# A change to a kernel

A Trainium2 kernel in raw Bass. Each change is traced through the code before it is run; then its result is given, and at the end why.

## The inputs

The reference program's inputs, by name, type and shape:

~~~text
x: float32 [4, 256, 256]
ctx_1024: float32 [4, 256, 128]
L0_attn_q_kernel: float32 [256, 2048]
L0_attn_k_kernel: float32 [256, 512]
L0_attn_v_kernel: float32 [256, 512]
L0_attn_out_kernel: float32 [2048, 256]
L0_xattn_Wq: float32 [128, 128]
L0_xattn_bq: float32 [128]
L0_xattn_Wk: float32 [128, 128]
L0_xattn_bk: float32 [128]
L0_ffn_shared_w1: float32 [2, 256, 176]
L0_ffn_shared_b1: float32 [2, 176]
L0_ffn_shared_w2: float32 [2, 176, 256]
L0_ffn_shared_b2: float32 [2, 256]
L0_ffn_routed_w1: float32 [16, 256, 176]
L0_ffn_routed_b1: float32 [16, 176]
L0_ffn_routed_w2: float32 [16, 176, 256]
L0_ffn_routed_b2: float32 [16, 256]
L0_ffn_centroids: float32 [16, 256]
L0_ffn_bias: float32 [16]
~~~

## The kernel

This version passes the check below. Parts that the changes do not touch are left out, as marked.

~~~python
from contextlib import ExitStack
import itertools
import numpy as np
import concourse.bass as bass
from concourse import mybir
F32 = mybir.dt.float32
F32R = mybir.dt.float32r
ALU = mybir.AluOpType
ACT = mybir.ActivationFunctionType
AX = mybir.AxisListType
P = 128
B, T, C = 4, 256, 256
KC = C // P
TT = T // P
NT = B * TT
H, HK, D = 16, 4, 128
G = H // HK
W = 128
SCALE = float(1.0 / np.sqrt(D))
MASKED = -1e30
CX = 128
CROSS = 2 * D + 64
NS, NR, KR, FF = 2, 16, 4, 176
NE = NS + NR
F = NE * FF
NC = -(-F // P)
LAST = F - (NC - 1) * P
UNGATED = NS * FF // P
TOP = NC - 1
UP_COLS = LAST + NR
DOWN_ROWS = LAST + NR + NS
NI = 2 * NC
AFTER = 3
EPS = 1e-5
THETA = 10000.0
N = B * T
HALF = 512
NEVER = -3e38
FAR = 3e38
I32 = mybir.dt.int32
RSQRT_BITS = 0x5F3759DF
NEWTON = 3
NEWTON_STEPS = 2 + 3 * NEWTON
SLOT_AT = {"q0": -1.5, "k0": -1.25, "q1": -0.75, "q2": -0.5, "q3": 1.75,
           "k1": 2.75, "q4": 4.75, "v1": 5.5, "v0": 6.5, "q5": 7.25, "q6": 7.75, "q7": 11,
           "n": 25.5, "m0": 26.5, "m1": 26.75, "y": 29.35}
WINDOW = -2.5
def in_window(at):
    w = int((at - WINDOW) // H)
    return w, at - H * w
SLOTS = sorted(SLOT_AT, key=lambda s: in_window(SLOT_AT[s])[1])
NSLOT = len(SLOTS)
LATE = [s for s in SLOTS if in_window(SLOT_AT[s])[0] == 1]
FILLS = [(turn, s) for turn in range(B + 1) for s in SLOTS if (turn if s in LATE else turn < B)]
ROPES = [s for s in SLOTS if s[0] in "kq"]
NROPE = len(ROPES)
HALVED = [s for s in ROPES if s != "q7"]
SPLITS = [s for s in SLOTS if s[0] == "v"]
NSPLIT = len(SPLITS)
LAST_M = [s for s in SLOTS if s[0] == "m"][-1]
LAST_V = [s for s in SLOTS if s[0] == "v"][-1]
RING = 2
AHEAD = RING
WORK_AT = {
    "pe": {"score": 0, "slot": 0, "turn": 3, "values0": 7.25, "values1": 9, "out0": 9.25,
           "out1": 11},
    "act": {"next x": 11.6, "slot": 0, "high": 1.2, "exp": 0.74, "probs_hi": 3, "heads_hi0": 7.25, "heads_hi1": 9.25,
            "normed 1": 25.2, "normed 2": 28.95},
    "dve": {"slot": 0, "top": -0.5, "recip": 0.74, "probs_lo": 3, "heads_lo0": 7.25, "heads_lo1": 9,
            "residual": 22.75, "moments 1": 23, "moments 2": 26.75},
    "pool": {"next x": 11.7, "slot": 0, "low": 0.35, "normalise": 0.5, "norm 1": 22.75, "norm 2": 26.75, "keep": 28.75},
}
LATER = {"act": {"y": -0.05}, "dve": {"n": -0.5, "m0": -0.75, "m1": -0.25, "y": -0.25}}
PIECE_NAMES = ["q0", "k", "q1", "q2", "v", "q3", "o0", "o1", "o2", "o3"]
PIECE_AT = dict(zip(PIECE_NAMES, (-2.1, -2.05, -2.0, 2.2, 2.3, 5.4, 6.6, 8.1, 10.1, 12.1)))
ONCE_AT = {
    "pe": {"cross 0": -2.6, "cross 1": -2.4, "energy 0": -2.3, "energy 1": -2.25,
           "attT 0": 1.1, "energy 2": 2.2, "attT 1": 2.6, "energy 3": 3.3, "attT 2": 6.0, "attT 3": 6.9},
    "act": {"cross 0": -2.6, "x": -2.5, "cross 1": -2.4, "e_exp 0": -0.98, "e_exp 1": -0.4, "attT 0": 1.3,
            "attT 1": 2.75, "e_exp 2": 3.1, "e_exp 3": 4.1, "attT 2": 6.2, "attT 3": 7.1},
    "dve": {"cross 0": -2.6, "cross 1": -2.4, "e_top 0": -1.3, "e_top 1": -0.9, "e_rsum 0": -0.85, "e_rsum 1": 0.55,
            "e_top 2": 2.6, "e_rsum 2": 3.3, "e_top 3": 3.55, "e_rsum 3": 4.3},
    "pool": {"x": -2.45, "e_norm 0": -0.85, "e_norm 1": 0.6, "e_norm 2": 3.3, "e_norm 3": 4.4},
}
def window_order(engine):
    events = []
    for work, lag in WORK_AT[engine].items():
        if work in ("high", "low"):
            events += [(SLOT_AT[s] + lag, work, s) for s in HALVED]
        elif work == "slot":
            events += [(SLOT_AT[s] + lag + LATER.get(engine, {}).get(s, 0), work, s) for s in SLOTS if engine != "pool" or s in ROPES]
        elif work in ("residual", "keep") or " " in work:
            events.append((lag, work, 0))
        elif work[-1] in "01":
# ... lines 95 to 98 left out
    assert all(window in (0, 1) for _, window, _, _ in turns), engine
    turns += [(at, "once", name, 0) for name, at in ONCE_AT[engine].items()]
    if engine in ("act", "dve"):
        turns += [(PIECE_AT[name], "once", "piece", PIECE_NAMES.index(name)) for name in PIECE_NAMES]
    return [(window, work, of) for _, window, work, of in sorted(turns, key=lambda e: e[0])]
def take_turn(engine, b, windows, doers):
    for window, work, of in window_order(engine):
        if window not in windows:
            continue
        if window == "once":
            doers["once"](work, of)
        else:
            doers[work](b - window, of)
def slot_count(b, s):
    turn = b + (s in LATE)
    if isinstance(turn, int):
        return FILLS.index((turn, s)) + 1
    return NSLOT * turn - len(LATE) + SLOTS.index(s) + 1
def freed_count(b, s):
    turn, n = b + (s in LATE), SLOTS.index(s)
    if isinstance(turn, int):
        before = [i for i, (_, other) in enumerate(FILLS[:slot_count(b, s) - 1]) if (n - SLOTS.index(other)) % 2 == 0]
        return before[-1] + 1 if before else 0
    return NSLOT * turn - len(LATE) + n - 1
def rope_count(b, s):
    return NROPE * b + ROPES.index(s) + 1
def halved_count(b, s):
    return len(HALVED) * b + HALVED.index(s) + 1
def split_count(b, s):
    return NSPLIT * b + SPLITS.index(s) + 1
def head_count(b, h):
    return H * b + h + 1 + AHEAD
def place(engine, name):
    return ORDER[engine].index(name) + 1
def pv_count(b, g, blk):
    return 2 * HK * b + 2 * g + blk + 2
def half_of(i):
    return divmod(i, NC)
def rows_of(i):
    return LAST if i % NC == TOP else P
def up_cols(c):
    return UP_COLS if c == TOP else P
def down_rows(c):
    return DOWN_ROWS if c == TOP else P
def is_top(i):
    return i % NC == TOP
def nth_up(i):
    return i - i // NC
def step_of(u):
    return u + u // (NC - 1)
NU = 2 * (NC - 1)
def split_place(c):
    return 1 if c == TOP else c + 2
def gate_count(i):
    h, c = half_of(i)
    return h * (NC - UNGATED) + c - UNGATED + 1
def gate_parts(i):
    c = i % NC
    parts, row, end = [], max(c * P, NS * FF), c * P + rows_of(i)
    while row < end:
        expert = row // FF
        stop = min(end, (expert + 1) * FF)
        parts.append((expert - NS, row - c * P, stop - c * P))
        row = stop
    return parts
def down_count(i):
    return i + 1 - (i >= NC)
NORM_TILES = ((0, 4), (4, 6), (6, 7), (7, 8))
NORM_ORDER = [("stats", 0), ("var", 0), ("shift", 0), ("stats", 1), ("var", 1), ("stats", 2), ("shift", 1),
              ("var", 2), ("stats", 3), ("var", 3), ("shift", 2), ("shift", 3)]
STORED_BY_ACT = 6
BY_DVE = (0, 1, 7)
BY_ACT = (2, 3, 4, 5, 6)
def final_count(work, g):
    count = 0
    for w, n in NORM_ORDER:
        a, z = NORM_TILES[n]
        count += {"stats": z - a, "var": z - a, "shift": 2 if n < len(NORM_TILES) - 1 else 1}[w]
        if (w, n) == (work, g):
            return count
def gates_loaded(i):
    return 16 * sum(len(gate_parts(j)) for j in range(i % 3, i + 1, 3) if j % NC >= UNGATED)
def rope_tables():
    fraction = np.arange(0, D, 2, dtype=np.float32) / np.float32(D)
    timescale = np.float32(THETA) ** fraction
    angle = np.arange(T, dtype=np.float32)[:, None] / timescale[None, :]
    cos, sin = np.cos(angle).T, np.sin(angle).T
    cos_t = np.concatenate([cos, cos], 0)
    sin_t = np.concatenate([-sin, sin], 0)
    return cos_t, sin_t
def window_mask():
    p, j = np.arange(W)[:, None], np.arange(2 * W)[None, :]
    return np.where((j >= p) & (j <= p + W), np.float32(0), np.float32(MASKED)).astype(np.float32)
def decoder_layer(nc, x, xt, cross_0, cross_1, pieces, w1, w2, small, tables_c, ident_c, out, gates_d):
    es = ExitStack()
    with es:
        def sb(name, shape, dt=F32, where=es):
            return where.enter_context(nc.sbuf_tensor(name, shape, dt))
        def sem(name):
            return es.enter_context(nc.semaphore(name))
        bank = [es.enter_context(nc.psum_tensor(f"bank{i}", [P, HALF], F32)) for i in range(8)]
# ... lines 200 to 213 left out
        q_lo = sb("q_lo", [P, 4, 2, W], F32R)
# ... lines 215 to 225 left out
        HT = NT // 2
        SC = NR + 4
# ... lines 228 to 251 left out
        q_hi = sb("q_hi", [P, 4, 2, W], F32R, att)
        by_sin = swapped
        queryT = sb("queryT", [P, 4, 2, T], F32, att)
        keyT = sb("keyT", [P, HK, T], F32, att)
# ... lines 256 to 280 left out
        k_hi, k_lo = ([t[:, :, b * T:(b + 1) * T] for b in (B - 2, B - 1)] for t in (x2T_hi, x2T_lo))
# ... lines 282 to 290 left out
        EARLY = 9
# ... lines 292 to 302 left out
        GATE_ROWS = slice(LAST, LAST + NR + NS)
# ... lines 304 to 308 left out
        high_done, low_done = sem("high_done"), sem("low_done")
# ... lines 310 to 337 left out
        def heads4(t, j):
            return t[:, :, j * HALF:(j + 1) * HALF]
# ... lines 340 to 343 left out
        PIECES = [by_name[name] for name in PIECE_NAMES]
        def piece_low(e, name):
            e.wait_ge(w_lo, PIECE_NAMES.index(name) + 1)
        def stage_view(n):
            return stage[:, n % 4, :].rearrange("p (k n) -> p k n", k=PIECES[n][2])
        def place_of(c):
            n = split_place(c) - 1
            return (w_early, n) if n < EARLY else (w_late, n - EARLY)
        def w1_hi(c, k):
            t, at = place_of(c)
            return t[:, at, k * P:k * P + up_cols(c)]
        def w1_hi_both(c):
            t, at = place_of(c)
            return t[:, at, 0:KC * P].rearrange("p (k f) -> p k f", k=KC)[:, :, 0:up_cols(c)]
        def w2_hi(c):
            t, at = place_of(c)
            return t[0:down_rows(c), at, KC * P:KC * P + C]
        def w1_part(w, c, k=None):
            cols = slice(c * P, c * P + up_cols(c))
            return w[:, :, cols] if k is None else w[:, k, cols]
        def w2_part(w, c):
            return w[0:down_rows(c), c, :]
        W_CHUNKS = ((0, UNGATED), (UNGATED, 8), (8, 16), (16, TOP), (TOP, NC))
        def w_group(c):
            return [g for g, (a, z) in enumerate(W_CHUNKS) if a <= c < z][0]
# ... lines 369 to 372 left out
        Y_PLACE = [(6, 0), (6, 1), (7, 0), (7, 1), (0, 0), (0, 1), (1, 0), (5, 0)]
        def y_tile(t):
            b, half = Y_PLACE[t]
            return bank[b][:, half * C:(half + 1) * C]
        def starts_bank(t):
            return Y_PLACE[t][1] == 0
        def second_queries(j):
            return queryT[:, j % 4, :, W:2 * W]
        def hid_of(i):
            h, c = half_of(i)
            return top_hid[h][0:DOWN_ROWS, :] if c == TOP else hid[:, nth_up(i) % 2, :]
        def is_last(b, g, blk):
            return isinstance(b, int) and b == B - 1 and g == HK - 1 and blk == 1
        def pv_of(b, g, blk):
            return prob_bank[1] if is_last(b, g, blk) else pv_bank
        E_BANK = [6, 7, 6, 7]
# ... lines 389 to 405 left out
            def load_next_x(b):
                sp.wait_ge(x_done, b + 1)
                sp.dma_start(xraw[:].rearrange("p k t -> p (k t)"),
                             xt[bass.ds(b + 1, 1)].rearrange("a p n -> p (a n)")).then_inc(ld_xt, 16)
# ... lines 410 to 421 left out
            def store_gates(h):
                sp.wait_ge(gatesT_done, h + 1)
                sp.dma_start(gates_d[h], top_hid[h][LAST:LAST + NR, :]).then_inc(gates_out, 16)
                sp.wait_ge(gates_out, 16 * (h + 1))
            def load_gates(i):
                for expert, a, z in gate_parts(i):
                    sp.dma_start(gate_rows[a:z, i % 3, :],
                                 gates_d[i // NC, expert:expert + 1, :].broadcast_to((z - a, HALF))).then_inc(ld_gates[i % 3], 16)
            def store_x(t):
                if t in BY_DVE:
                    sp.wait_ge(x3_by_dve, BY_DVE.index(t) + 1)
                else:
                    sp.wait_ge(x3_by_act, BY_ACT.index(t) + 1)
                sp.dma_start(out_v[:, t, :], res[:, t, :]).then_inc(stored, 16)
# ... lines 436 to 455 left out
        def _(e):
            def keep_busy(n):
                for _ in range(n):
                    nc.tensor.matmul(bank[2][:], idle_rows[:, 0:P], idle_rows[:, 0:HALF], start=True, stop=True)
            def three(o, sh, sl, mh, ml, first, last, **kw):
                nc.tensor.matmul(o, sh, mh, start=first, stop=False, **kw)
                nc.tensor.matmul(o, sh, ml, start=False, stop=False, **kw)
                return nc.tensor.matmul(o, sl, mh, start=False, stop=last, **kw)
            def up_top(h):
                e.wait_ge(w1_done, split_place(TOP))
                e.wait_ge(emptied, slot_count(2 * h + 1 if h else 2, "y"))
                if h == 1:
                    e.wait_ge(oT_done, pv_count(B - 1, HK - 1, 1))
                cols = slice(h * HALF, (h + 1) * HALF)
                for k in range(KC):
                    mm = three(top_bank[h][0:UP_COLS, :], w1_hi(TOP, k), w1_part(w1_lo, TOP, k),
                               x2T_hi[:, k, cols], x2T_lo[:, k, cols], k == 0, k == KC - 1)
                mm.then_inc(top_up_done, 1)
            def turn_logits(h):
                e.wait_ge(logits_out, h + 1)
                rows = slice(LAST, LAST + NR)
                for t in range(HT):
                    mm = nc.tensor.transpose(logits[:, t * NR:(t + 1) * NR], top_hid[h][rows, t * P:(t + 1) * P],
                                             ident[rows, rows])
                mm.then_inc(routed, 1)
            def turn_gates(h):
                e.wait_ge(gates_done, h + 1)
                for t in range(HT):
                    own = gates[:, h, t * (NR + NS):t * (NR + NS) + DOWN_ROWS]
                    mm = nc.tensor.transpose(gates_bank[0:DOWN_ROWS, t * P:(t + 1) * P], own, ident[:])
                mm.then_inc(gates_turned, 1)
# ... lines 487 to 522 left out
            def down_pair(i, u):
                return down_tiles(i, (2 * u, 2 * u + 1))
            def down_tiles(i, tiles):
                h, c = half_of(i)
                n, r = down_rows(c), i % 3
                for t in tiles:
                    tok = slice(t * P, (t + 1) * P)
                    mm = three(y_tile(HT * h + t), hid_hi[0:n, r, tok], hid_lo[0:n, r, tok], w2_hi(c), w2_part(w2_lo, c),
                               c == 0 and starts_bank(HT * h + t), c == NC - 1, skip_group_check=True)
                    if c == NC - 1:
                        mm.then_inc(y_tile_done, 1)
                return mm
            def slot(b, s):
                n, kind, j = SLOTS.index(s), s[0], int(s[1:] or 0)
                o = proj_bank[n % 2]
                if not (isinstance(b, int) and freed_count(b, s) == 0):
                    e.wait_ge(emptied, freed_count(b, s))
                if kind in "ny":
# ... lines 541 to 560 left out
                    e.wait_ge(x_done, b + 1)
                    for a in range(2):
                        for k in range(KC):
                            f = slice((2 * j + a) * D, (2 * j + a + 1) * D)
                            mm = three(o[:, a * T:(a + 1) * T], wh[:, k, f], wl[:, k, f],
                                       xT_hi[:, k, :], xT_lo[:, k, :], k == 0, k == KC - 1)
                mm.then_inc(projected, 1)
            def score(b, h):
                s = h // 2
                needed = max((f"q{s}", f"k{h // 8}"), key=ROPES.index)
                e.wait_ge(rope_add, rope_count(b, needed))
                e.wait_ge(score_read, head_count(b, h - 2))
                q = queryT[:, s % 4, h % 2, :]
                o = score_bank[h % 2]
                nc.tensor.matmul(o[:, 0:W], q[:, 0:W], keyT[:, h // G, 0:W], start=True, stop=True)
                if h >= H - 2 or isinstance(b, int) and b == 0:
                    mm = nc.tensor.matmul(o[:, W:3 * W], q[:, W:2 * W], keyT[:, h // G, :], start=True, stop=True)
                else:
                    e.wait_ge(low_done, halved_count(b, needed))
                    mm = three(o[:, W:3 * W], q_hi[:, s % 4, h % 2, :], q_lo[:, s % 4, h % 2, :],
                               k_hi[h // 8][:, h // G % 2, :], k_lo[h // 8][:, h // G % 2, :], True, True)
                mm.then_inc(scored, 1)
            def turn(b, h):
                if isinstance(b, int) and b == 0 and h == 0:
                    e.wait_ge(ld_ident, 16)
                e.wait_ge(norm_done, head_count(b, h))
                e.wait_ge(pT_done, head_count(b, h - 2))
                for k in range(3):
                    mm = nc.tensor.transpose(prob_bank[h % 2][:, k * W:(k + 1) * W],
                                             nprobs[:, h % RING, k * W:(k + 1) * W], ident[:])
                mm.then_inc(turned, 1)
            def values(b, g, blk):
                e.wait_ge(pT_done, head_count(b, G * g + G - 1))
                e.wait_ge(emptied, slot_count(b, LAST_V))
                if isinstance(b, int) and b == 0 and g == 0 and blk == 0:
                    after("act", "attT 2")
                if not is_last(b, g, blk):
                    e.wait_ge(oT_done, pv_count(b, g, blk) - 1)
                f = slice(g * D, (g + 1) * D)
# ... lines 600 to 607 left out
            def project_out(b, g, blk):
                if isinstance(b, int) and b == 0 and g == 0 and blk == 0:
                    after("act", "attT 3")
                if g == 0 and blk == 0:
                    e.wait_ge(res_done, b + 1)
                piece_low(e, f"o{g}")
                e.wait_ge(oT_done, pv_count(b, g, blk))
                for a in range(G):
                    q = slice(a * W, (a + 1) * W)
                    mm = three(attn_bank[:, blk * C:(blk + 1) * C], oT_hi[:, blk, q], oT_lo[:, blk, q],
                               wo_hi[:, G * g + a, :], wo_lo[:, G * g + a, :],
                               g == 0 and blk == 0 and a == 0, g == HK - 1 and a == G - 1,
                               skip_group_check=True)
                if g == HK - 1 and blk == 1:
                    mm.then_inc(attn_done, 1)
            n = [0]
            def step(mm, name):
                assert ORDER["pe"][n[0]] == name, (ORDER["pe"][n[0]], name)
                n[0] += 1
                mm.then_inc(pe, 1)
            def after(engine, name):
                e.wait_ge({'act': act, 'dve': dve}[engine], place(engine, name))
            def once(work, of):
                if work[:-2] == "cross":
                    h = int(work[-1])
# ... lines 633 to 716 left out
        def _(e):
            def piece(n):
                e.wait_ge(ld_stage[n % 4], 16 * (n // 4 + 1))
                nc.scalar.copy(PIECES[n][0], stage_view(n)).then_inc(w_hi, 1)
            def split(c):
                if c == TOP:
                    e.wait_ge(rope_add, NROPE * B)
                    e.wait_ge(projected, max(slot_count(B - 1, s) for s in SLOTS if s[0] in "kqv"))
                if split_place(c) - 1 == EARLY:
                    e.wait_ge(pv_done, pv_count(B - 1, HK - 1, 1))
                g = w_group(c)
                e.wait_ge(ld_w[g], 32)
                nc.scalar.copy(w1_hi_both(c), w1_part(w1_raw, c)).then_inc(w1_hi_done, 1)
                nc.scalar.copy(w2_hi(c), w2_part(w2_raw, c)).then_inc(w2_hi_done, 1)
            def relu(i):
                u = nth_up(i)
                e.wait_ge(z_done, u + 1)
                if u >= 2:
                    e.wait_ge(hid_done, step_of(u - 2) + 1)
                nc.scalar.activation(hid[:, u % 2, :], z_bank[u % 3][:], ACT.Relu,
                                     bias=b1_cols[:, i % NC:i % NC + 1]).then_inc(relu_done, 1)
            def top_out(h):
                e.wait_ge(top_up_done, h + 1)
                nc.scalar.copy(top_hid[h][LAST:UP_COLS, :], top_bank[h][LAST:UP_COLS, :]).then_inc(logits_out, 1)
                nc.scalar.activation(top_hid[h][0:LAST, :], top_bank[h][0:LAST, :], ACT.Relu,
                                     bias=b1_cols[0:LAST, TOP:NC]).then_inc(top_relu_done, 1)
            def hid_high(i):
                h, c = half_of(i)
                if is_top(i):
                    e.wait_ge(gatesT_done, h + 1)
                    e.wait_ge(gated, gate_count(i))
                elif c < UNGATED:
                    e.wait_ge(relu_done, nth_up(i) + 1)
                else:
                    e.wait_ge(gated, gate_count(i))
                if i >= 3:
                    e.wait_ge(y_done, down_count(i - 3))
                nc.scalar.copy(hid_hi[0:down_rows(c), i % 3, :], hid_of(i)).then_inc(hid_hi_done, 1)
            def score_exp(h):
                e.wait_ge(routed, h + 1)
                nc.scalar.activation(sig[:].rearrange("p t r -> p (t r)"), logits, ACT.Exp, scale=-1.0).then_inc(score_exp_done, 1)
            def final_std(g):
                a, o = NORM_TILES[g]
                e.wait_ge(eps_set, 1)
                e.wait_ge(final, final_count("var", g))
                nc.scalar.activation(ln_std[:, a:o], ln_mv[:, a:o, 1:2].rearrange("p t a -> p (t a)"), ACT.Sqrt,
                                     bias=ln_eps[:, 0:1]).then_inc(std_done, 1)
            def final_scale(g, tiles):
                e.wait_ge(final, final_count("shift", g))
                for t in tiles:
                    if t in BY_ACT:
                        nc.scalar.activation(res[:, t, :], y_tile(t), ACT.Identity, bias=ln_shift[:, t:t + 1],
                                             scale=ln_rstd[:, t:t + 1]).then_inc(x3_by_act, 1)
            def split_x(b):
                e.wait_ge(ld_xt, 16 * (b + 1))
                nc.scalar.copy(xT_hi[:], xraw[:]).then_inc(x_hi_done, 1)
            def slot(b, s):
                n, kind, j = SLOTS.index(s), s[0], int(s[1:] or 0)
                if kind in "nm":
# ... lines 776 to 778 left out
                if kind == "y":
                    e.wait_ge(w_lo, len(PIECES))
                    e.sem_inc(act_passed, 1)
                    nc.scalar.copy(x2T_hi[:, :, bass.ds(b * T, T)],
# ... lines 783 to 785 left out
                else:
# ... lines 787 to 791 left out
                    nc.scalar.copy(swapped[half:D, r % 2, :], o[0:half, :]).then_inc(swap_done, 1)
            def high(b, s):
                if isinstance(b, int) and b == 0:
                    return
                j = int(s[1])
                e.wait_ge(rope_add, rope_count(b, s))
                if s[0] == "k":
                    e.wait_ge(w_lo, len(PIECES))
                    ins = nc.scalar.copy(k_hi[j], keyT[:, 2 * j:2 * j + 2, :])
                else:
                    ins = nc.scalar.copy(q_hi[:, j % 4, :, :], second_queries(j))
                ins.then_inc(high_done, 1)
            def softmax_exp(b, h):
                u, w = h % 2, h % RING
                e.wait_ge(score_read, head_count(b, h))
                e.wait_ge(norm_done, head_count(b, h - RING))
                nc.scalar.activation(probs[:, w, 0:W], scores[:, u, 0:W], ACT.Exp, bias=ntop[:, u, 0:1],
                                     scale=-1.0, accum_out=psums[:, w, 0:1])
                nc.scalar.activation(probs[:, w, W:3 * W], scores[:, u, W:3 * W], ACT.Exp, bias=ntop[:, u, 1:2],
                                     scale=-1.0, accum_out=psums[:, w, 1:2]).then_inc(exp_done, 1)
            def normed(b, which):
                m = 2 * b + which
                e.wait_ge(newton_done, NEWTON_STEPS * (m + 1))
                e.sem_inc(act_passed, 1)
                for t in range(TT):
                    ins = nc.scalar.activation(xln[:, t, :], xln[:, t, :], ACT.Identity, bias=newton[:, 2, t:t + 1],
                                               scale=newton[:, 0, t:t + 1])
                ins.then_inc(ln_done, 1)
            def probs_hi(b, h):
                e.wait_ge(turned, head_count(b, h))
                nc.scalar.copy(pT_hi[:, (h // G) % 2, :, h % G, :],
                               prob_bank[h % 2][:, 0:3 * W].rearrange("p (k q) -> p k q", k=3)).then_inc(pT_hi_done, 1)
            def heads_hi(b, g, blk):
                e.wait_ge(pv_done, pv_count(b, g, blk))
                nc.scalar.copy(oT_hi[:, blk, :], pv_of(b, g, blk)[:]).then_inc(oT_hi_done, 1)
            n = [0]
            def step(ins, name):
                assert ORDER["act"][n[0]] == name, (ORDER["act"][n[0]], name)
                n[0] += 1
                ins.then_inc(act, 1)
            def after(name):
                e.wait_ge(pe, place("pe", name))
            def after_dve(name):
                e.wait_ge(dve, place("dve", name))
            def once(work, of):
                if work == "x":
                    split_x(0)
# ... lines 839 to 926 left out
            final_scale(2, [6])
            e.wait_ge(x3_by_act, len(BY_ACT))
            e.dma_start(out_v[:, STORED_BY_ACT, :], res[:, STORED_BY_ACT, :]).then_inc(stored, 16)
        @block.vector
        def _(e):
            low = lambda o, full, hi: nc.vector.tensor_tensor(o, full, hi.bitcast(F32), ALU.subtract)
            def piece(n):
                e.wait_ge(w_hi, n + 1)
                low(PIECES[n][1], stage_view(n), PIECES[n][0]).then_inc(w_lo, 1)
            def gate(i):
                if i % NC < UNGATED:
                    return
                if is_top(i):
                    e.wait_ge(top_relu_done, half_of(i)[0] + 1)
                else:
                    e.wait_ge(relu_done, nth_up(i) + 1)
                e.wait_ge(ld_gates[i % 3], gates_loaded(i))
                rows = slice(gate_parts(i)[0][1], rows_of(i))
                own = hid_of(i)[rows, :]
                nc.vector.tensor_tensor(own, own, gate_rows[rows, i % 3, :], ALU.mult).then_inc(gated, 1)
            def hid_low(i):
                n = down_rows(i % NC)
                e.wait_ge(hid_hi_done, i + 1)
                low(hid_lo[0:n, i % 3, :], hid_of(i), hid_hi[0:n, i % 3, :]).then_inc(hid_done, 1)
            def twice(h, u):
                e.wait_ge(y_done, down_count(NC * h + u))
                e.wait_ge(kept, 2 * h + 2)
                t = HT * h + 2 * u
                if not starts_bank(t + 1):
                    pair = bank[Y_PLACE[t][0]][:]
                    ins = nc.vector.scalar_tensor_tensor(pair, res[:, t:t + 2, :].rearrange("p t c -> p (t c)"), 2.0, pair,
                                                         ALU.mult, ALU.add)
                else:
                    for v in (t, t + 1):
                        ins = nc.vector.scalar_tensor_tensor(y_tile(v), res[:, v, :], 2.0, y_tile(v), ALU.mult, ALU.add)
                ins.then_inc(twice_done, 1)
            g = [0]
            def gating_step(ins):
                g[0] += 1
                ins.then_inc(gating, 1)
            def gating_settled():
                e.wait_ge(gating, g[0])
            def sigmoid(h):
                e.wait_ge(score_exp_done, h + 1)
                gating_step(nc.vector.tensor_scalar(sig[:], sig[:], 1.0, None, ALU.add))
                gating_settled()
                gating_step(nc.vector.reciprocal(sig[:], sig[:]))
                gating_settled()
                gating_step(nc.vector.tensor_tensor(choice[:, :, 0:NR], sig[:],
                                                    gbias_sb.rearrange("p (a r) -> p a r", a=1).broadcast_to((P, HT, NR)), ALU.add))
            def best_four():
                gating_settled()
                for t in range(HT):
                    ins = nc.vector.max(best[:, t, :], choice[:, t, 0:NR])
                gating_step(ins)
                gating_settled()
                gating_step(nc.vector.memset(best[:, :, KR:8], NEVER))
                gating_settled()
                for t in range(HT):
                    ins = nc.vector.match_replace(taken[:, t, :], best[:, t, :], choice[:, t, :], -NEVER)
                gating_step(ins)
# ... lines 988 to 1002 left out
            def copy_gates(h):
                e.wait_ge(gates_turned, h + 1)
                if h == 0:
                    e.wait_ge(rope_add, NROPE * B)
                nc.vector.tensor_copy(top_hid[h][GATE_ROWS, :], gates_bank[GATE_ROWS, :]).then_inc(gatesT_done, 1)
            def slot(b, s):
                n, kind, j = SLOTS.index(s), s[0], int(s[1:] or 0)
                o = proj_bank[n % 2]
                if kind == "y":
                    e.wait_ge(x2_hi_done, b + 1)
                    tokens = bass.ds(b * T, T)
                    low(x2T_lo[:, :, tokens], o[:].rearrange("p (k t) -> p k t", k=KC), x2T_hi[:, :, tokens]).then_inc(emptied, 1)
                    return
                if kind == "n":
# ... lines 1017 to 1023 left out
                if kind == "v":
                    e.wait_ge(split_hi, split_count(b, s))
                    low(v_lo[:, j, :], o[:], v_hi[:, j, :]).then_inc(emptied, 1)
                    return
                r = ROPES.index(s)
                if isinstance(b, int) and b == 0 and r == 0:
                    e.wait_ge(ld_tables, 16)
                e.wait_ge(swap_done, rope_count(b, s))
                if not (isinstance(b, int) and b == 0 and r < 2):
                    e.wait_ge(rope_add, rope_count(b, s) - 2)
                two = lambda a: a.rearrange("p (a t) -> p a t", a=2)
                both = lambda a: a.rearrange("p (a t) -> p a t", a=1).broadcast_to((P, 2, T))
                nc.vector.tensor_tensor(two(by_cos[:, r % 2, :]), two(o[:]), both(cos_t), ALU.mult).then_inc(emptied, 1)
                nc.vector.tensor_tensor(two(by_sin[:, r % 2, :]), two(swapped[:, r % 2, :]), both(sin_t),
                                        ALU.mult).then_inc(rope_mul, 1)
            def mask_and_top(b, h):
                u = h % 2
                e.wait_ge(scored, H * b + h + 1)
                e.wait_ge(exp_done, head_count(b, h - 2))
                e.sem_inc(dve_passed, 1)
                o = score_bank[u]
                nc.vector.tensor_tensor_reduce(scores[:, u, 0:W], o[:, 0:W], mask[:, W:2 * W], -SCALE, FAR,
                                               ALU.add, ALU.min, ntop[:, u, 0:1])
                nc.vector.tensor_tensor_reduce(scores[:, u, W:3 * W], o[:, W:3 * W], mask, -SCALE, FAR,
                                               ALU.add, ALU.min, ntop[:, u, 1:2]).then_inc(score_read, 1)
            def recip(b, h):
                e.wait_ge(exp_done, head_count(b, h))
                nc.vector.reciprocal(rsums[:, h % RING, :], psums[:, h % RING, :]).then_inc(rsum_done, 1)
            def probs_lo(b, h):
                e.wait_ge(pT_hi_done, head_count(b, h))
                g = (h // G) % 2
                low(pT_lo[:, g, :, h % G, :], prob_bank[h % 2][:, 0:3 * W].rearrange("p (k q) -> p k q", k=3),
                    pT_hi[:, g, :, h % G, :]).then_inc(pT_done, 1)
            def heads_lo(b, g, blk):
                e.wait_ge(oT_hi_done, pv_count(b, g, blk))
                low(oT_lo[:, blk, :], pv_of(b, g, blk)[:], oT_hi[:, blk, :]).then_inc(oT_done, 1)
            def residual(b, _):
                e.wait_ge(attn_done, b + 1)
                if not (isinstance(b, int) and b == 0):
                    e.wait_ge(projected, slot_count(b - 1, "y"))
                    e.wait_ge(kept, b)
                nc.vector.tensor_tensor(xln[:], attn_bank[:].rearrange("p (t c) -> p t c", t=TT),
                                        res[:, bass.ds(b * TT, TT), :], ALU.add).then_inc(res_done, 1)
            def moments_of(b, which):
                m = 2 * b + which
                if which == 0:
                    e.wait_ge(res_done, b + 2)
                else:
                    e.wait_ge(emptied, slot_count(b, LAST_M))
                e.sem_inc(dve_passed, 1)
                for t in range(TT):
                    ins = nc.vector.bn_stats(bn[:, t, :], xln[:, t, :])
                ins.then_inc(stats_done, 1)
                e.wait_ge(stats_done, m + 1)
                if which or not (isinstance(b, int) and b == 0):
                    e.wait_ge(ln_done, m)
                e.sem_inc(dve_passed, 1)
                for t in range(TT):
                    ins = nc.vector.bn_aggr(moments[:, t, :], bn[:, t, :])
                ins.then_inc(aggr_done, 1)
                e.wait_ge(aggr_done, m + 1)
                var = moments[:, :, 1:2].rearrange("p t a -> p (t a)")
                nc.vector.tensor_scalar(var_eps[:], var, EPS, 1.0, ALU.add, ALU.mult)
                nc.vector.tensor_scalar(negated[:, 1, :], moments[:, :, 0:1].rearrange("p t a -> p (t a)"), -1.0, None, ALU.mult)
                nc.vector.tensor_scalar(negated[:, 0, :], var, EPS, -0.5, ALU.add, ALU.mult).then_inc(moments_done, 1)
            n = [0]
            def step(ins, name):
                assert ORDER["dve"][n[0]] == name, (ORDER["dve"][n[0]], name)
                n[0] += 1
                ins.then_inc(dve, 1)
            def after(name):
                e.wait_ge(pe, place("pe", name))
            def after_act(name):
                e.wait_ge(act, place("act", name))
            def once(work, of):
                if work == "piece":
                    piece(of)
                elif work[:-2] == "cross":
                    h = int(work[-1])
                    after(f"xp 1 {h}")
                    step(nc.vector.tensor_scalar(xkT[:, h * HALF:(h + 1) * HALF], bank[6 + h][:], xb_cols[:, 1:2], None,
                                                 ALU.add), f"xkT {h}")
                elif work[:-2] == "e_top":
                    c = int(work[-1])
                    after(f"energy {c}")
                    step(nc.vector.tensor_reduce(e_ntop[:, c, :], bank[E_BANK[c]][:].rearrange("p (t s) -> p t s", t=TT),
                                                 AX.X, ALU.max, negate=True), work)
                else:
                    c = int(work[-1])
                    after_act(f"e_exp {c}")
                    step(nc.vector.reciprocal(e_rsum[:, c, :], e_sum[:, c, :]), work)
            for s in (score_read, rsum_done, pT_done):
                e.sem_inc(s, AHEAD)
            for s in (oT_done, res_done):
                e.sem_inc(s, 1)
            doers = {"slot": slot, "top": mask_and_top, "recip": recip, "probs_lo": probs_lo, "once": once,
                     "heads_lo0": lambda b, g: heads_lo(b, g, 0), "heads_lo1": lambda b, g: heads_lo(b, g, 1),
                     "residual": residual, "moments 1": lambda b, _: moments_of(b, 0),
                     "moments 2": lambda b, _: moments_of(b, 1)}
            nc.vector.memset(idle_rows[:, 0:HALF], 1.0).then_inc(idle_set, 1)
            nc.vector.memset(choice[:, :, NR:SC], NEVER)
            nc.vector.memset(ln_eps[:], EPS).then_inc(eps_set, 1)
            nc.vector.memset(gates[:], 1.0)
            take_turn("dve", 0, (0, "once"), doers)
            e.wait_ge(ld_res, 16)
            with e.Fori(1, B) as b:
                take_turn("dve", b, (0, 1), doers)
            f = [0]
            def final_step(ins):
                f[0] += 1
                ins.then_inc(final, 1)
            def final_stats(g):
                a, o = NORM_TILES[g]
                for t in range(a, o):
                    if t < 6:
                        e.wait_ge(y_tile_done, t - t % 2 + 2)
                    else:
                        e.wait_ge(y_tile_done, t + 1)
                    final_step(nc.vector.bn_stats(ln_stats[:, t, :], y_tile(t)))
                assert f[0] == final_count("stats", g)
            def final_var(g):
                a, o = NORM_TILES[g]
                e.wait_ge(final, final_count("stats", g))
                for t in range(a, o):
                    final_step(nc.vector.bn_aggr(ln_mv[:, t, :], ln_stats[:, t, :]))
                assert f[0] == final_count("var", g)
            def final_shift(g):
                a, o = NORM_TILES[g]
                e.wait_ge(std_done, g + 1)
                final_step(nc.vector.reciprocal(ln_rstd[:, a:o], ln_std[:, a:o]))
                e.wait_ge(final, f[0])
                if g < len(NORM_TILES) - 1:
                    final_step(nc.vector.scalar_tensor_tensor(ln_shift[:, a:o], ln_mv[:, a:o, 0:1].rearrange("p t a -> p (t a)"), -1.0,
                                                              ln_rstd[:, a:o], ALU.mult, ALU.mult))
                assert f[0] == final_count("shift", g)
            def final_norm(g):
                a, o = NORM_TILES[g]
                for t in range(a, o):
                    if t in BY_DVE:
                        nc.vector.tensor_scalar(res[:, t, :], y_tile(t), ln_mv[:, t, 0:1], ln_rstd[:, t:t + 1],
                                                ALU.subtract, ALU.mult).then_inc(x3_by_dve, 1)
            z = B - 1
            e.wait_ge(projected, max(slot_count(z, s) for s in SLOTS if s[0] in "kqv"))
# ... lines 1167 to 1189 left out
            for u in range(2, NU):
# ... lines 1191 to 1202 left out
                if i == 7:
                    slot(z, "m0")
                    slot(z, "m1")
                    moments_of(z, 1)
                if i == 11:
                    slot(z, "y")
                if i == 15:
                    sigmoid(1)
# ... lines 1211 to 1231 left out
            final_stats(3)
            final_var(3)
            final_shift(2)
            final_shift(3)
            final_norm(3)
        @block.gpsimd
        def _(e):
            def slot(b, s):
                if s[0] not in "kq":
                    return
                r, j = ROPES.index(s), int(s[1])
                o = keyT[:, 2 * j:2 * j + 2, :] if s[0] == "k" else queryT[:, j % 4, :, :]
                e.wait_ge(rope_mul, rope_count(b, s))
                nc.gpsimd.tensor_tensor(o.rearrange("p a t -> p (a t)"), by_cos[:, r % 2, :], by_sin[:, r % 2, :],
                                        ALU.add).then_inc(rope_add, 1)
            def low_parts(b, s):
                if isinstance(b, int) and b == 0:
                    return
                j = int(s[1])
                e.wait_ge(high_done, halved_count(b, s))
                if s[0] == "k":
                    ins = nc.gpsimd.tensor_tensor(k_lo[j], keyT[:, 2 * j:2 * j + 2, :], k_hi[j].bitcast(F32), ALU.subtract)
                else:
                    ins = nc.gpsimd.tensor_tensor(q_lo[:, j % 4, :, :], second_queries(j), q_hi[:, j % 4, :, :].bitcast(F32), ALU.subtract)
                ins.then_inc(low_done, 1)
            def normalise(b, h):
                u = h % RING
                e.wait_ge(rsum_done, head_count(b, h))
                e.wait_ge(turned, head_count(b, h - RING))
                e.sem_inc(pool_passed, 1)
                nc.gpsimd.tensor_scalar(nprobs[:, u, 0:W], probs[:, u, 0:W], rsums[:, u, 0:1], 1.0, ALU.mult, ALU.mult)
                nc.gpsimd.tensor_scalar(nprobs[:, u, W:3 * W], probs[:, u, W:3 * W], rsums[:, u, 1:2], 1.0,
                                        ALU.mult, ALU.mult).then_inc(norm_done, 1)
            def up_low(c):
                e.wait_ge(w1_hi_done, split_place(c))
                nc.gpsimd.tensor_tensor(w1_part(w1_lo, c), w1_part(w1_raw, c), w1_hi_both(c).bitcast(F32),
                                        ALU.subtract).then_inc(w1_done, 1)
            def down_low(c):
                e.wait_ge(w2_hi_done, split_place(c))
                nc.gpsimd.tensor_tensor(w2_part(w2_lo, c), w2_part(w2_raw, c), w2_hi(c).bitcast(F32),
                                        ALU.subtract).then_inc(w2_done, 1)
            def split_low(c):
                up_low(c)
                down_low(c)
            def keep(b, _):
                e.wait_ge(ln_done, 2 * b + 2)
                e.sem_inc(pool_passed, 1)
                nc.gpsimd.tensor_copy(res[:, bass.ds(b * TT, TT), :], xln[:]).then_inc(kept, 1)
            def layer_norm(b, which):
                m = 2 * b + which
                done = [0]
                def settled(ins):
                    done[0] += 1
                    ins.then_inc(newton_done, 1)
                    e.wait_ge(newton_done, NEWTON_STEPS * m + done[0])
                e.wait_ge(moments_done, m + 1)
                e.sem_inc(pool_passed, 1)
                y = newton[:, 0, :]
                by_root = lambda a, n: a.rearrange("p (a t) -> p a t", a=1).broadcast_to((P, n, TT))
                settled(nc.gpsimd.tensor_scalar(y.bitcast(I32), var_eps[:].bitcast(I32), -0.5, float(RSQRT_BITS),
                                                ALU.mult, ALU.add))
                settled(nc.gpsimd.tensor_tensor(newton[:, 1:3, :], negated[:], by_root(y, 2), ALU.mult))
                for _ in range(NEWTON):
                    settled(nc.gpsimd.tensor_tensor(factor[:], y, newton[:, 1, :], ALU.mult))
                    e.sem_inc(pool_passed, 1)
                    settled(nc.gpsimd.tensor_scalar(factor[:], factor[:], 1.5, 1.0, ALU.add, ALU.mult))
                    settled(nc.gpsimd.tensor_tensor(newton[:], newton[:], by_root(factor[:], 3), ALU.mult))
                assert done[0] == NEWTON_STEPS
            def x_low(b):
                e.wait_ge(x_hi_done, b + 1)
                nc.gpsimd.tensor_tensor(xT_lo[:], xraw[:], xT_hi[:].bitcast(F32), ALU.subtract).then_inc(x_done, 1)
            def once(work, of):
                if work == "x":
                    x_low(0)
                    return
                c = int(work[-1])
                e.wait_ge(dve, place("dve", f"e_rsum {c}"))
                for t in range(TT):
                    ins = nc.gpsimd.tensor_scalar(e_exp[:, c, t, :], e_exp[:, c, t, :], e_rsum[:, c, t:t + 1], 1.0,
                                                  ALU.mult, ALU.mult)
                ins.then_inc(e_normed, 1)
            for s in (norm_done, turned):
                e.sem_inc(s, AHEAD)
            e.sem_inc(low_done, len(HALVED))
            doers = {"next x": lambda b, _: x_low(b + 1), "once": once, "slot": slot, "low": low_parts, "normalise": normalise, "keep": keep, "norm 1": lambda b, _: layer_norm(b, 0),
                     "norm 2": lambda b, _: layer_norm(b, 1)}
            take_turn("pool", 0, (0, "once"), doers)
            with e.Fori(1, B - 1) as b:
                take_turn("pool", b, (0, 1), doers)
            take_turn("pool", B - 1, (0, 1), dict(doers, **{"next x": lambda b, _: None}))
            z = B - 1
            up_low(TOP)
            normalise(z, 13)
            normalise(z, 14)
            normalise(z, 15)
            down_low(TOP)
            for c in range(6):
                split_low(c)
            layer_norm(z, 0)
            for c in range(6, 11):
                split_low(c)
            layer_norm(z, 1)
            for c in range(11, 13):
                split_low(c)
            keep(z, 0)
            for c in range(13, TOP):
                split_low(c)
def once_order(engine, steps):
    return [n for w in sorted(ONCE_AT[engine], key=ONCE_AT[engine].get) for n in steps.get(w, [w])]
ORDER = {
    "pe": once_order("pe", {f"cross {h}": [f"xp {a} {h}" for a in range(2)] for h in range(2)}),
    "act": once_order("act", {"x": [], **{f"cross {h}": [f"xqT {h}"] for h in range(2)}}),
    "dve": once_order("dve", {f"cross {h}": [f"xkT {h}"] for h in range(2)}),
}
def laid_out(inputs):
# ... lines 1347 to 1368 left out
def kernel(**inputs):
# ... lines 1370 to 1373 left out
    for name, a in laid_out(inputs).items():
        a = np.ascontiguousarray(a)
        arrays[f"in_{name}"] = a
        args.append(nc.dram_tensor(f"in_{name}", a.shape, mybir.dt.from_np(a.dtype), kind="ExternalInput").ap())
    out = nc.dram_tensor("out", (B, T, C), F32, kind="ExternalOutput").ap()
    gates_d = nc.dram_tensor("gates_d", (2, NR, HALF), F32, kind="Internal").ap()
# ... lines 1380 to 1383 left out
~~~

## The check

Each version is built for the chip and then run in the instruction-level simulator with its race detector on. The run must end, and the outputs must be finite and agree with the reference within bounds. A version can fail by a data race, a semaphore race, a deadlock, NaN or inf, wrong values, a read of memory that it has not written, or a refusal by the build. The simulator fills memory that was never written with NaN and refuses most reads of bytes that still belong to an earlier tile.

## Change 1, to the kernel above

~~~diff
--- before.py
+++ after.py
@@ -66,9 +66,9 @@
            "out1": 11},
     "act": {"next x": 11.6, "slot": 0, "high": 1.2, "exp": 0.74, "probs_hi": 3, "heads_hi0": 7.25, "heads_hi1": 9.25,
             "normed 1": 25.2, "normed 2": 28.95},
-    "dve": {"slot": 0, "top": -0.5, "recip": 0.74, "probs_lo": 3, "heads_lo0": 7.25, "heads_lo1": 9,
+    "dve": {"slot": 0, "low": 1.0, "top": -0.5, "recip": 0.74, "probs_lo": 3, "heads_lo0": 7.25, "heads_lo1": 9,
             "residual": 22.75, "moments 1": 23, "moments 2": 26.75},
-    "pool": {"next x": 11.7, "slot": 0, "low": 0.35, "normalise": 0.5, "norm 1": 22.75, "norm 2": 26.75, "keep": 28.75},
+    "pool": {"next x": 11.7, "slot": 0, "normalise": 0.5, "norm 1": 22.75, "norm 2": 26.75, "keep": 28.75},
 }
 LATER = {"act": {"y": -0.05}, "dve": {"n": -0.5, "m0": -0.75, "m1": -0.25, "y": -0.25}}
 PIECE_NAMES = ["q0", "k", "q1", "q2", "v", "q3", "o0", "o1", "o2", "o3"]
@@ -1046,6 +1046,16 @@
                                                ALU.add, ALU.min, ntop[:, u, 0:1])
                 nc.vector.tensor_tensor_reduce(scores[:, u, W:3 * W], o[:, W:3 * W], mask, -SCALE, FAR,
                                                ALU.add, ALU.min, ntop[:, u, 1:2]).then_inc(score_read, 1)
+            def low_parts(b, s):
+                if isinstance(b, int) and b == 0:
+                    return
+                j = int(s[1])
+                e.wait_ge(high_done, halved_count(b, s))
+                if s[0] == "k":
+                    ins = nc.vector.tensor_tensor(k_lo[j], keyT[:, 2 * j:2 * j + 2, :], k_hi[j].bitcast(F32), ALU.subtract)
+                else:
+                    ins = nc.vector.tensor_tensor(q_lo[:, j % 4, :, :], second_queries(j), q_hi[:, j % 4, :, :].bitcast(F32), ALU.subtract)
+                ins.then_inc(low_done, 1)
             def recip(b, h):
                 e.wait_ge(exp_done, head_count(b, h))
                 nc.vector.reciprocal(rsums[:, h % RING, :], psums[:, h % RING, :]).then_inc(rsum_done, 1)
@@ -1112,11 +1122,12 @@
                     c = int(work[-1])
                     after_act(f"e_exp {c}")
                     step(nc.vector.reciprocal(e_rsum[:, c, :], e_sum[:, c, :]), work)
+            e.sem_inc(low_done, len(HALVED))
             for s in (score_read, rsum_done, pT_done):
                 e.sem_inc(s, AHEAD)
             for s in (oT_done, res_done):
                 e.sem_inc(s, 1)
-            doers = {"slot": slot, "top": mask_and_top, "recip": recip, "probs_lo": probs_lo, "once": once,
+            doers = {"slot": slot, "low": low_parts, "top": mask_and_top, "recip": recip, "probs_lo": probs_lo, "once": once,
                      "heads_lo0": lambda b, g: heads_lo(b, g, 0), "heads_lo1": lambda b, g: heads_lo(b, g, 1),
                      "residual": residual, "moments 1": lambda b, _: moments_of(b, 0),
                      "moments 2": lambda b, _: moments_of(b, 1)}
@@ -1244,16 +1255,6 @@
                 e.wait_ge(rope_mul, rope_count(b, s))
                 nc.gpsimd.tensor_tensor(o.rearrange("p a t -> p (a t)"), by_cos[:, r % 2, :], by_sin[:, r % 2, :],
                                         ALU.add).then_inc(rope_add, 1)
-            def low_parts(b, s):
-                if isinstance(b, int) and b == 0:
-                    return
-                j = int(s[1])
-                e.wait_ge(high_done, halved_count(b, s))
-                if s[0] == "k":
-                    ins = nc.gpsimd.tensor_tensor(k_lo[j], keyT[:, 2 * j:2 * j + 2, :], k_hi[j].bitcast(F32), ALU.subtract)
-                else:
-                    ins = nc.gpsimd.tensor_tensor(q_lo[:, j % 4, :, :], second_queries(j), q_hi[:, j % 4, :, :].bitcast(F32), ALU.subtract)
-                ins.then_inc(low_done, 1)
             def normalise(b, h):
                 u = h % RING
                 e.wait_ge(rsum_done, head_count(b, h))
@@ -1312,8 +1313,7 @@
                 ins.then_inc(e_normed, 1)
             for s in (norm_done, turned):
                 e.sem_inc(s, AHEAD)
-            e.sem_inc(low_done, len(HALVED))
-            doers = {"next x": lambda b, _: x_low(b + 1), "once": once, "slot": slot, "low": low_parts, "normalise": normalise, "keep": keep, "norm 1": lambda b, _: layer_norm(b, 0),
+            doers = {"next x": lambda b, _: x_low(b + 1), "once": once, "slot": slot, "normalise": normalise, "keep": keep, "norm 1": lambda b, _: layer_norm(b, 0),
                      "norm 2": lambda b, _: layer_norm(b, 1)}
             take_turn("pool", 0, (0, "once"), doers)
             with e.Fori(1, B - 1) as b:
~~~

### Trace

1. The hunks in order.
 - `WORK_AT["dve"]` gains `"low": 1.0` between "slot" and "top"; `WORK_AT["pool"]` loses `"low": 0.35`.
 - The vector block gains `low_parts`: it waits on `high_done`, reads `keyT`/`queryT` and `k_hi`/`q_hi`, writes `k_lo`/`q_lo`, and increments `low_done`.
 - The vector block gains `e.sem_inc(low_done, len(HALVED))` and a "low" doer.
 - The gpsimd block loses `low_parts`, that initial increment and the doer.
 - No shape, PSUM bank or allocation changes.

2. Operands. `nc.vector.tensor_tensor` reads two SBUF tensors and writes SBUF on all 128 partitions, each starting at partition 0. The Trainium skill's VectorE page warns of inputs that start in different quadrants; here both start in quadrant 0. The bitcast form matches the existing `low` lambda. This is legal.

3. Counts. `ROPES` in window order is q0, k0, q1, q2, q3, k1, q4, q5, q6, q7, so `HALVED` has 9 names. The vector engine starts `low_done` at 9, standing in for batch 0, where `low_parts` returns at once. Batch 1 then needs 10 for q0, 11 for k0, 12 for q1. All increments of `low_done` now come from one engine, as before, so no wait is met by mixed increments.

4. Does moving the reader off Pool leave `queryT[:, 0]` open to the rope add of q4? The score of heads 0 and 1 waits for `low_done`, `top` waits for `scored`, and the vector engine then issues the q4 multiplies whose `rope_mul` the Pool add awaits: `e.wait_ge(rope_mul, rope_count(b, s))`. Provided those heads proceed, that chain orders the read before the overwrite.

5. Places in the vector order. "low" uses `SLOT_AT[s] + lag`: q0 at -0.5, k0 at -0.25, q1 at 0.25, q2 at 0.5, q3 at 2.75, k1 at 3.75, q4 at 5.75, q5 at 8.25, q6 at 8.75. The lines placing per-head work such as "top" are partly left out. The lags (score 0, top -0.5, exp 0.74), 16 heads per window and `at - H * w` indicate head index plus lag. On that reading `top` of head h stands at h - 0.5, and head 0 at -0.5.

6. Could the vector engine wait on `high_done` for something ACT cannot reach? ACT places high q0 at -0.3 and high k0 at -0.05. Before -0.3 in that window ACT does, for instance, exp of head 14 of the previous batch at -1.26, needing `top` at 13.5 - 16 = -2.5, already passed. Nothing in ACT's printed earlier work needs a vector instruction after low q0. This wait closes.

7. Could PE need a low part that stands behind a `top` waiting for PE? In `score`, for head 0, `needed = max((f"q{s}", f"k{h // 8}"), key=ROPES.index)` chooses between q0 (index 0) and k0 (index 1): k0. In batch 1 `b` is the loop variable, so the else branch runs `e.wait_ge(low_done, halved_count(b, needed))`, which is 9 + 1 + 1 = 11.

8. On the vector queue at batch 1: low q0 at -0.5 (ahead of `top` in a stable sort, raising `low_done` to at most 10), then `top` of head 0 at -0.5, which executes `e.wait_ge(scored, H * b + h + 1)`, that is 17. Low k0 comes later, at -0.25. PE raises `scored` to 17 only after head 0's score, which needs 11. The eleventh increment lies behind the wait for 17 on the same in-order queue. No other engine increments `low_done` now. This is a cycle.

9. Before the change Pool did low k0 at -1.25 + 0.35 = -0.9 on its own queue, independent of the vector engine's `top`, so PE could go on. The tie at -0.5 does not matter: even with low q0 first, k0 is missing.

10. Other heads: head 2 needs q1 (0.25 against `top` at 1.5), head 8 needs q4 (5.75 against 7.5), head 10 needs q5 (8.25 against 9.5), head 12 needs q6 (8.75 against 11.5). Heads 14 and 15 skip the wait. Only head 0 is blocked, in the first loop trip.

11. Batch 0 has no low parts and takes the full-precision score, so nothing new goes wrong there. The forecast is a hang at batch 1, head 0: PE waits for `low_done` 11 while the vector engine waits for `scored` 17. It does not depend on timing; the one reservation is the left-out placement line.

Verdict before the run: it deadlocks (chance of passing: 4 in 100).

### Result

The version deadlocked.

~~~text
DeadlockException: Deadlock detected!
simulate(): machine quiescent with 12 timeline(s) still parked — deadlock:
  Core 0: PE waits for DVE, DVE waits for PE.
  The program has branches, so an instruction said to be still to come may never run.
  Core 0: PE is stuck at I-797 (Matmult, kernel.py:461): low_done (Sem115) is 10 and must be >= 11. DVE I-3993 (TensorTensor, kernel.py:1057) adds 1 on each pass of its loop, and DVE is stuck in that loop at I-4000; 8 more instructions would add to it.
  Core 0: DVE is stuck at I-4000 (EventSemaphore, just before kernel.py:1045): scored (Sem120) is 16 and must be >= 17. PE I-662 (Matmult, kernel.py:577) adds 1 on each pass of its loop, and PE is stuck in that loop at I-797; 17 more instructions would add to it.
  Core 0: ACT is stuck at I-2831 (TensorCopy, kernel.py:822): turned (Sem125) is 15 and must be >= 16. PE I-671 (Matmult, kernel.py:589) adds 1 on each pass of its loop, and PE is stuck in that loop at I-797; 20 more instructions would add to it.
  Core 0: PL is stuck at I-4916 (EventSemaphore, just before kernel.py:1263): rsum_done (Sem123) is 17 and must be >= 18. DVE I-3938 (Reciproca
~~~

## Trying a fix

Steps 7 and 8 hold. PE sits at `low_done` 10 against 11, and DVE at `scored` 16 against 17; the eleventh increment is low k0 at -0.25, behind `top` of head 0 at -0.5. One repair is to put low k0 ahead of that `top`, so a lag under 0.75; 0.7 moves every low part and keeps them on DVE.

~~~diff
--- before.py
+++ after.py
@@ -67,5 +67,5 @@
     "act": {"next x": 11.6, "slot": 0, "high": 1.2, "exp": 0.74, "probs_hi": 3, "heads_hi0": 7.25, "heads_hi1": 9.25,
             "normed 1": 25.2, "normed 2": 28.95},
-    "dve": {"slot": 0, "low": 1.0, "top": -0.5, "recip": 0.74, "probs_lo": 3, "heads_lo0": 7.25, "heads_lo1": 9,
+    "dve": {"slot": 0, "low": 0.7, "top": -0.5, "recip": 0.74, "probs_lo": 3, "heads_lo0": 7.25, "heads_lo1": 9,
             "residual": 22.75, "moments 1": 23, "moments 2": 26.75},
     "pool": {"next x": 11.7, "slot": 0, "normalise": 0.5, "norm 1": 22.75, "norm 2": 26.75, "keep": 28.75},
~~~

Low q0 and k0 now stand at -0.8 and -0.55, before `top` of head 0, so `low_done` reaches 11. The risk is DVE waiting earlier for ACT: high k0 stands at -0.05, behind exp of head 15, whose `top` is at -1.5, and the q2 swap, which likely needs only k0's multiply at -1.25. The later low parts show no cycle either. Counts and memory stay as they are, so a pass is likely, left-out lines aside. Chance of passing: 90 in 100.

The patched version passed the check.

The run confirms that with a lag of 0.7 every low part finds its high part in time, so the patch cures the fault (not run on a chip). All low parts stay on DVE. The one lag also moves the other eight 0.3 earlier, which did not need it: in the failing run `low_done` was 10, so low q0 already stood ahead of head 0's `top` in the tie at -0.5. By the same tie order a lag of exactly 0.75 should put low k0 ahead as well (not run), so the bound "under 0.75" was slightly too strict. That the `top` of heads 0 and 15 stand at -0.5 and -1.5 rests on left-out placement lines.

## Why change 1 failed

On one in-order queue, an increment behind a wait cannot help to satisfy that wait. In the kernel before the change, Pool did the low parts on its own queue, so no `top` stood ahead of low k0.

The rule comes from the code and message, with the Trainium skill's statement that the VectorE queue is strict FIFO and matmuls run in program order. A chip would hang as well (not run).

The trace in hindsight. The forecast was right; steps 7 and 8 decided it. Step 5 rested on the left-out placement lines; the vector engine's stop before head 0's `top`, with low q0 done, supports its order. Step 6 skipped ACT's left-out slot waits; that low q0 was done shows that high q0 had finished. Step 10's comparisons for later heads recount correctly, but the run of the failing version did not get past head 0 of batch 1. The patched version ran through those heads, with its low parts 0.3 earlier, so it does not test the lag of 1.0 there.

To carry over. When work moves from one in-order queue to another that also consumes its downstream result, check for each consumer that the moved increment stands before the new queue's wait on that result, starting with the first item of the loop.
